# A change to a kernel

A Trainium2 kernel in raw Bass. Each change is traced through the code before it is run; then its result is given, and at the end why.

## The inputs

From the reference program:

~~~python
kernel_name = 'mk_seq_preln_d2_jaxref_r8_3e2ecb'
~~~

The reference program's inputs, by name, type and shape:

~~~text
L0_attn_inputs: float32 [4, 512, 128]
L0_attn_A: float32 [128]
L0_attn_BC: float32 [128, 128]
L0_ffn_wqkv: float32 [2, 128, 1536]
L0_ffn_q_scale: float32 [2, 64]
L0_ffn_k_scale: float32 [2, 64]
L0_ffn_wo: float32 [2, 512, 128]
L0_ffn_ln_g: float32 [2, 128]
L0_ffn_ln_b: float32 [2, 128]
L0_ffn_w1: float32 [2, 128, 682]
L0_ffn_b1: float32 [2, 682]
L0_ffn_w2: float32 [2, 341, 128]
L0_ffn_b2: float32 [2, 128]
L1_attn_Wq: float32 [128, 128]
L1_attn_bq: float32 [128]
L1_attn_Wk: float32 [128, 128]
L1_attn_bk: float32 [128]
L1_attn_Wv: float32 [128, 1024]
L1_attn_bv: float32 [1024]
L1_attn_gamma: float32 [128]
L1_attn_beta: float32 [128]
L1_ffn_gate_w: float32 [128, 32]
L1_ffn_shared_gate_w: float32 [128, 256]
L1_ffn_shared_up_w: float32 [128, 256]
L1_ffn_shared_down_w: float32 [256, 128]
L1_ffn_routed_gate_w: float32 [32, 128, 256]
L1_ffn_routed_up_w: float32 [32, 128, 256]
L1_ffn_routed_down_w: float32 [32, 256, 128]
~~~

## The kernel

This version passes the check below. Parts that the changes do not touch are left out, as marked.

~~~python
import concourse.bass as bass
from concourse import mybir
from contextlib import ExitStack
FP = mybir.dt.float32
BF = mybir.dt.bfloat16
I32 = mybir.dt.int32
U32 = mybir.dt.uint32
ALU = mybir.AluOpType
ACT = mybir.ActivationFunctionType
AX = mybir.AxisListType
P = 128
BATCH, SEQ = 4, 512
TOK = BATCH * SEQ
NT = SEQ // P
TILES = TOK // P
PAIRS = BATCH // 2
EPS = 1e-5
BANK = 512
LAYERS, HEADS, DH, WIN = 2, 8, 64, 64
# ... lines 20 to 28 left out
PARTS = 6
RUNS = ((0, 0, 0, 3), (3, 0, 1, 2), (5, 0, 2, 1))
LEAD = 22
KS = PARTS * DK
NSH = 3
EXP, INTER = 32, 256
IC = INTER // P
SLOT_TILES = TILES + EXP - 1
AHEAD = 4
LOOP_TILES = -(-SLOT_TILES // AHEAD) * AHEAD
# ... lines 39 to 44 stand in the diff
COUNTED = {
    "DVE": ("ln_stats", "ln_mv", "ln_out", "scanned", "x1", "hT_hi", "ssq", "root", "normed", "rot_a", "rotated", "smax", "diffed", "o_rec",
            "o_norm", "y_att", "hs_top", "acted", "y_out"),
# ... lines 48 to 52 left out
def build(nc, A, out):
    with ExitStack() as ctx:
        def sb(name, shape, dt=FP):
            return ctx.enter_context(nc.sbuf_tensor(name, shape, dt))
        def sem(name):
            return ctx.enter_context(nc.semaphore(name))
        region_a = sb("region_a", [P, EXP * 2 * INTER])
        region_d = sb("region_d", [P, EXP * IC * P + 88])
        region_b = sb("region_b", [P, 10400])
        region_r = sb("region_r", [P, 2 * 4096])
        used = {}
        def part(region, width, dt=FP):
            at = used.get(region.name, 0)
            used[region.name] = at + width
            assert used[region.name] <= region.shape[1], (region.name, used[region.name])
            return region[:, at:at + width]
        KZW = WIN + SEQ
        kz = [part(region_a, HP * 2 * KZW).rearrange("p (h z t) -> p h z t", h=HP, z=2) for _ in range(2)]
# ... lines 71 to 77 stand in the diff
        w1 = [part(region_d, 2 * HC * HW).rearrange("p (g c n) -> p g c n", g=2, c=HC) for _ in range(LAYERS)]
        w2 = [part(region_d, HC * P).rearrange("p (c n) -> p c n", c=HC) for _ in range(LAYERS)]
        tab_c, tab_s = (part(region_d, LAYERS * NT * 2 * DH).rearrange("p (l t z d) -> p l t z d", l=LAYERS, t=NT, z=2)
# ... lines 81 to 89 left out
        xr = sb("xr", [P, TILES, P])
        y = [sb(f"y{s}", [P, NT, P]) for s in range(2)]
        hT = [sb(f"hT{s}", [P, SEQ]) for s in range(2)]
        pts = [sb(f"pts{i}", [P, HEADS, P]) for i in range(2)]
# ... lines 94 to 124 left out
        half_st = H1 * SEQ // 2
        qst = [stack(region_b, 0), stack(region_b, half_st), stack(region_r, 0)]
        kst = [stack(region_b, 2 * half_st), stack(region_b, 3 * half_st), stack(region_r, half_st)]
# ... lines 128 to 133 left out
        qk_f = [pts[0][:, i * 4:(i + 1) * 4, :].rearrange("p h q -> p (h q)") for i in range(2)]
# ... lines 135 to 138 left out
        att = y[1]
# ... lines 140 to 147 left out
        arec = sb("arec", [P, 2, 16])
        def part_of(z, r):
            return qk_parts[z][:, 2 - r if z else r, :]
# ... lines 151 to 171 stand in the diff
        actT = [region_r[:, 6912 + i * INTER:6912 + (i + 1) * INTER] for i in range(2)]
        ys = [region_r[:, 7424 + i * P:7424 + (i + 1) * P] for i in range(AHEAD)]
        rmax, rev2, esc, score, slot_f = (region_b[:, 8608 + i * TILES:8608 + (i + 1) * TILES] for i in range(5))
        slot_i = region_b[:, 8688:8704].bitcast(U32)
# ... lines 176 to 183 stand in the diff
        mask_f = region_r[:, 2048:2048 + 2 * P].rearrange("p (m k) -> p m k", m=2)
        ps = ctx.enter_context(nc.psum_tensor("ps", [P, 8 * BANK], FP))
        def bank(n, width=BANK, of=1):
            return ps[:, n * BANK:n * BANK + width * of]
        S = {n: sem(n) for n in (
            "x_in", "small_in", "w_in", "tabs", "idn", "zero_p", "masks",
            "ln_turn", "norm_turn", "v_turn", "ln_stats", "ln_mv", "ln_eps", "ln_rstd", "ln_out",
            "xnT_mm", "scanned", "bc_mm", "x1", "y_in", "yT_mm", "hT_lo", "hT_hi",
            "qk_mm", "v_mm", "squared", "ssq", "ssq_c", "length", "root", "newton", "rnormed", "normed", "rot_a", "rot_bb", "rotated",
            "v_sb", "qkT_mm", "qkT_sb", "s_mm", "smax", "diffed", "pT_mm", "exped", "o_mm",
# ... lines 194 to 197 left out
        T = {n: sem("l1_" + n) for n in (
            "w_in", "wv_in", "wv", "q_bias", "vv", "zero", "ones", "xn_mm", "xn_sb", "qk_mm", "qk_sb", "v_mm", "v_sb", "part", "rest", "parts", "stored",
            "d_mm", "mx", "ms_mm", "ms_part", "ms_sb", "f_mm", "ex", "pv", "at_sb", "sel_mm", "rec", "att", "x3")}
# ... lines 201 to 215 stand in the diff
                step(PASSES - 1, r, True)
        def l1_steps():
            n = BATCH * 16
            for what, b in (("stat", 0), ("pre", 0), ("stat", 1), ("qk", 0), ("sums", 0), ("val", 0), ("pre", 1),
                            ("split", 0), ("load", 0), ("stat", 2), ("qk", 1), ("val", 1), ("split", 1), ("load", 1),
                            ("pre", 2)):
# ... lines 222 to 230 stand in the diff
                    yield "shift", 0, 0
                if m in early:
                    yield *early[m], 0
            for g in range(n):
# ... lines 235 to 238 left out
                if m % 16 == 0 and 16 < m <= n:
                    yield "shift", m // 16 - 1, 0
                if g % 16 == 1 and g > 16:
# ... lines 242 to 252 stand in the diff
            return 2 * l + s
        def ut(l, s, t):
# ... lines 255 to 259 left out
        NLN = 8
# ... lines 261 to 265 left out
        def _(sp):
# ... lines 267 to 273 left out
            for l in range(LAYERS):
                sp.dma_start(wqkv[l], A["wqkv"][l, :, :]).then_inc(S["w_in"], 16)
                sp.dma_start(wo[l], A["wo"][l, :, :].rearrange("(c p) n -> p c n", p=P)).then_inc(S["w_in"], 16)
                sp.dma_start(w1[l], A["w1"][l, :, :, :, :]).then_inc(S["w_in"], 16)
                sp.dma_start(w2[l][0:HW], A["w2"][l, :, :, :].rearrange("c p n -> p c n")).then_inc(S["w_in"], 16)
            for dst, src in ((wq, A["wq"]), (wk, A["wk"]), (gb1[:, :], A["gb1"]), (bqk[:, :], A["bqk"]),
# ... lines 280 to 286 stand in the diff
                for l in range(LAYERS):
                    for s in range(2):
                        sp.wait_ge(S["v_sb"], after(it, NUT, ut(l, s, 3) + 1))
                        sp.sem_inc(S["v_turn"], 1)
# ... lines 291 to 305 left out
            for what, b, i in l1_steps():
                k, g = b % 3, 16 * b + i
                if what == "probs" and g % 3 == 1 and chunks:
                    kind, e0 = chunks.pop(0)
                    sp.wait_ge(T["ex"], g)
                    if (kind, e0) == ("gu", 28):
                        sp.wait_ge(T["pv"], 8 * (BATCH - 1))
                        sp.wait_ge(T["v_sb"], BATCH)
                    if kind == "gu":
# ... lines 315 to 321 stand in the diff
                        sp.dma_start(dst, src).then_inc(M["w_in"], 16)
                if what == "load" and b == 2:
                    sp.wait_ge(T["wv"], 1)
                if what == "split":
                    if b:
                        sp.wait_ge(st_in[(b - 1) % 3], 16 * 2 * len(RUNS) * ((b - 1) // 3 + 1))
                    for z in range(2):
                        sp.wait_ge(T["parts"], 2 * b + z + 1)
# ... lines 330 to 339 left out
                if what == "shift":
                    sp.wait_ge(T["ms_sb"], b + 1)
                    for j in range(NSH):
                        sp.dma_start(qst[k][KS + j:KS + j + 1, :, :].rearrange("p h (q t) -> p (h q) t", q=NT),
# ... lines 344 to 366 stand in the diff
                sp.dma_start(rows, xr[:, b * NT:(b + 1) * NT, :]).then_inc(S["stored"], 16)
            for r in range(AHEAD):
                sp.wait_ge(xs_in[r], 16 * (PASSES + (r < XT)))
            sp.wait_ge(S["stored"], 16 * BATCH)
        @block.gpsimd
        def _(pool):
            g = nc.gpsimd
            for name in COUNTED["Pool"]:
                pool.sem_inc(S[name], 1)
            g.memset(zeros, 0.0).then_inc(M["zeros"], 1)
# ... lines 377 to 445 left out
            for what, b, i in l1_steps():
                if what == "stat":
# ... lines 448 to 451 left out
                    g.tensor_tensor(var_eps[:, 0:NT], var_eps[:, 0:NT], eps[:, 0:NT], ALU.mult).then_inc(T["vv"], 1)
                    pool.wait_ge(T["vv"], 2 * b + 2)
                    g.tensor_tensor(var_eps[:, 0:NT], var_eps[:, 0:NT], mv[:, :, 1], ALU.add).then_inc(S["ln_eps"], 1)
                    pool.wait_ge(S["ln_eps"], after(PAIRS, NLN, n + 1))
                    g.tensor_tensor(rstd[:, :], var_eps[:, 0:NT], neg_half[:, 0:NT], ALU.pow).then_inc(S["ln_rstd"], 1)
                if (what, b) == ("stat", 0):
                    for k in range(3):
                        if k == 2:
                            pool.wait_ge(M["zeroed"], 16)
                        g.memset(z_pad(v1[k]), 0.0).then_inc(T["zero"], 1)
# ... lines 462 to 472 stand in the diff
                        g.tensor_tensor(qk_f[z], qk_f[z], part_of(z, 0), ALU.subtract).then_inc(T["rest"], 1)
# ... lines 474 to 479 stand in the diff
                    g.tensor_tensor(var_eps[:, 0:NT], mv[:, :, 1], eps[:, 0:NT], ALU.add).then_inc(S["ln_eps"], 1)
# ... lines 481 to 497 stand in the diff
            for name in COUNTED["ACT"]:
                a.sem_inc(S[name], 1)
            a.wait_ge(S["small_in"], 9 * 16)
            with a.Fori(0, PAIRS) as it:
                for l in range(LAYERS):
                    def lower_half(s):
                        a.wait_ge(S["yT_mm"], after(it, NU, unit(l, s) + 1))
                        act_(hT[s][0:64, :], ps[0:64, 5 * BANK:6 * BANK], ACT.Copy).then_inc(S["hT_lo"], 1)
# ... lines 506 to 546 left out
                    for m in range(2 * HC):
                        n = HC * unit(l, 0) + m
                        a.wait_ge(S["up_mm"], after(it, HC * NU, n + 1))
                        a.wait_ge(S["acted"], after(it, HC * NU, n))
                        act_(gel[:, :], ps[0:HW, ((5, 1)[m % 2]) * BANK:((5, 1)[m % 2] + 1) * BANK], ACT.Gelu,
# ... lines 552 to 557 stand in the diff
                if what == "pre":
                    a.wait_ge(T["xn_mm"], b + 1)
# ... lines 560 to 563 left out
                if what == "qk":
                    a.wait_ge(T["qk_mm"], b + 1)
                    if b:
                        a.wait_ge(T["parts"], 2 * b)
# ... lines 568 to 577 left out
                if what == "probs":
                    a.wait_ge(T["f_mm"], 16 * b + i + 1)
                    if 8 * b + i // 2 - 1 > 0:
                        a.wait_ge(T["pv"], 8 * b + i // 2 - 1)
                    dst = pt[(i // 2) % 2][:, (i % 2) * 2:(i % 2) * 2 + 2, :].rearrange("p h t -> p (h t)")
                    act_(dst, bank(l1_bank[what, b, i], of=2), ACT.Exp).then_inc(T["ex"], 1)
                if (what, i) == ("probs", 10) or what == "end":
                    hg = int(what == "end")
                    a.wait_ge(T["pv"], 8 * b + 4 * (hg + 1))
# ... lines 587 to 602 stand in the diff
                    a.wait_ge(M["gu_mm"], j - 1)
                act_(xsT[t % 2], bank(t % 2)[:, 0:P], ACT.Copy).then_inc(M["xT_sb"], 1)
            def gate_sb(t, j):
                a.wait_ge(M["gu_mm"], j + 1)
                if not (isinstance(j, int) and j < 2):
                    a.wait_ge(M["r_act"], j - 1)
                act_(silu_r[t % 2], bank(2 + t % 2)[:, 0:INTER], ACT.Silu).then_inc(M["r_silu"], 1)
            def back_sb(t, j):
                a.wait_ge(M["actT_mm"], j + 1)
# ... lines 612 to 625 left out
        def _(v):
# ... lines 627 to 665 left out
            with v.Fori(0, PAIRS) as it:
# ... lines 667 to 678 left out
                for l in range(LAYERS):
# ... lines 680 to 686 left out
                    def normalise(u):
                        t, n = u % NT, UT * l + u
                        qk = bank((n % 2) * 2, of=2)
# ... lines 690 to 713 left out
                    def scores_out(u):
                        n = UT * l + u
                        sc = bank((n % 2) * 2, of=2).rearrange("p (h k) -> p h k", h=HEADS)
# ... lines 717 to 786 left out
                    for m in range(1, 2 * HC):
                        gated_l0(m)
# ... lines 789 to 794 stand in the diff
                xb = xr[:, b * NT:(b + 1) * NT, :]
                if what == "stat":
                    if b:
                        v.wait_ge(S["ln_out"], after(PAIRS, NLN, b))
# ... lines 799 to 833 left out
                if what == "end":
# ... lines 835 to 839 left out
                    d.tensor_tensor(att[:, :, :].rearrange("p t c -> p (t c)").rearrange("p (b j g) -> p b j g", b=2, j=16),
                                    o[:, :, :, 0:VG], arec[:, :, :].unsqueeze(3).to_broadcast([P, 2, 16, VG]), ALU.mult)\
                     .then_inc(T["att"], 1)
                    v.wait_ge(T["att"], b + 1)
                    xb = xr[:, b * NT:(b + 1) * NT, :]
                    d.tensor_tensor(xb, xb, att[:, :, :], ALU.add).then_inc(T["x3"], 1)
                if what == "rstat":
                    v.wait_ge(T["x3"], b + 1)
                    v.wait_ge(S["ln_out"], after(PAIRS, NLN, BATCH + b))
                    norm_stats(PAIRS, BATCH + b, xb)
                if what == "rpre":
# ... lines 851 to 885 stand in the diff
                                 consts[:, EXP:EXP + TILES].unsqueeze(1).to_broadcast([P, EXP, TILES]), ALU.is_gt))
            link(d.tensor_reduce(ntile, m1.rearrange("p (e k) -> p e k", e=EXP), AX.X, ALU.add))
            link(d.tensor_tensor_scan(incl, ones_f[:, :], ntile, 0.0, ALU.mult, ALU.add))
            link(d.tensor_tensor(base_e, incl, ntile, ALU.subtract))
            link(d.scalar_tensor_tensor(out=te(m1), in0=base_e.unsqueeze(1).to_broadcast([P, TILES, EXP]), scalar=float(P),
                                        in1=te(bank(0)), op0=ALU.mult, op1=ALU.add))
# ... lines 892 to 914 stand in the diff
                    v.wait_ge(M["actT_mm"], j - 1)
                d.tensor_tensor(act_r[t % 2], silu_r[t % 2], bank(2 + t % 2)[:, INTER:2 * INTER], ALU.mult)\
                 .then_inc(M["r_act"], 1)
            def dve_step(i, r, last):
# ... lines 919 to 932 stand in the diff
        def _(pe):
            mm, tr = nc.tensor.matmul, nc.tensor.transpose
            for name in COUNTED["PE"]:
                pe.sem_inc(S[name], 1)
# ... lines 937 to 939 left out
            pe.wait_ge(S["w_in"], 8 * 16)
# ... lines 941 to 1113 left out
            def pair_of_banks(what, b, i, reader):
                at = l1_bank[what, b, i] // 2
                pe.wait_ge(*ring[at])
                ring[at] = reader
                return 2 * at
            def values1(b, i):
                hg, kt = i // 4, i % 4
                pe.wait_ge(T["ex"], 16 * b + 2 * i + 2)
                if kt == 0:
                    if b:
                        pe.wait_ge(T["att"], b)
                    if i == 0:
                        pe.wait_ge(T["v_sb"], b + 1)
                for h in range(4):
                    last = mm(ps[32 * h:32 * (h + 1), (6 + hg) * BANK:(7 + hg) * BANK],
# ... lines 1129 to 1136 stand in the diff
                    for t in range(NT):
                        last = tr(bank(n0)[:, t * P:(t + 1) * P], z1[:, t, :], ident[:, :])
                    last.then_inc(T["xn_mm"], 1)
                if what == "qk":
                    n0 = pair_of_banks(what, b, i, (T["part"], 4 * b + 2))
                    pe.wait_ge(T["xn_sb"], b + 1)
                    mm(bank(n0), wq, xn1[:, :], start=True, stop=True)
                    mm(bank(n0 + 1), wk, xn1[:, :], start=True, stop=True).then_inc(T["qk_mm"], 1)
                if what == "val":
                    n0 = pair_of_banks(what, b, i, (T["v_sb"], b + 1))
# ... lines 1147 to 1150 left out
                if what == "max":
                    n0 = pair_of_banks(what, b, i, (T["mx"], 16 * b + i + 1))
# ... lines 1153 to 1159 left out
                if what == "shift":
                    n0 = pair_of_banks(what, b, i, (T["ms_sb"], b + 1))
                    pe.wait_ge(T["mx"], 16 * (b + 1))
                    tr(ps[0:H1 * NT, n0 * BANK:n0 * BANK + P], mneg[b % 2][:, :], ident[:, :]).then_inc(T["ms_mm"], 1)
# ... lines 1164 to 1170 stand in the diff
                        last = mm(bank(n0 + j), kst[k][0:KS + NSH, h0 + j, kt * P:(kt + 1) * P],
                                  qst[k][0:KS + NSH, h0 + j, :], start=True, stop=True)
                    last.then_inc(T["f_mm"], 1)
                    if i % 2 == 0 and (b or i):
                        values1(*divmod(8 * b + i // 2 - 1, 8))
                if what == "rpre":
                    n0 = pair_of_banks(what, b, i, (M["hT_sb"], b + 1))
                    pe.wait_ge(S["ln_out"], after(PAIRS, NLN, BATCH + b + 1))
                    for t in range(NT):
# ... lines 1180 to 1186 stand in the diff
                        c0 = b * SEQ + t * P
                        last = mm(bank(n0)[:, t * EXP:(t + 1) * EXP], hT_m[:, c0:c0 + P], gate_w, start=True, stop=True)
                    last.then_inc(M["logits"], 1)
# ... lines 1190 to 1199 left out
                                last = mm(dst, cols[:, :, l], sel[:, par, :].rearrange("p (j g) -> p j g", j=2),
                                          start=True, stop=True)
                    last.then_inc(T["sel_mm"], 1)
# ... lines 1203 to 1227 stand in the diff
                rest = TILES - 1 - t
                mm(bank(0)[:, (t + 1) * EXP:].rearrange("p (t e) -> p t e", e=EXP), ones_b,
                   hot[:, t, :].unsqueeze(1).to_broadcast([P, rest, EXP]), start=False, stop=True,
                   skip_group_check=True)
# ... lines 1232 to 1239 stand in the diff
            def expert_of(t, i):
                return pe.value_load(exp_of[0:1, bass.ds(i * AHEAD + t, 1)], min_val=0, max_val=EXP - 1)
            def gate_up(t, i, e):
                pe.wait_ge(M["xT_sb"], i * AHEAD + t + 1)
                mm(bank(2 + t % 2), xsT[t % 2], wgu[:, bass.ds(e, 1), :].rearrange("p a n -> p (a n)"),
                   start=True, stop=True).then_inc(M["gu_mm"], 1)
            def gated_T(t, i):
                pe.wait_ge(M["r_act"], i * AHEAD + t + 1)
# ... lines 1248 to 1276 left out
def rotary_tables(np):
# ... lines 1278 to 1285 left out
    sc = np.power(base[None, :], power[:, None]).astype(f)
    sc = np.concatenate([sc, sc], -1)
# ... lines 1288 to 1291 left out
    def lay(x):
        return np.ascontiguousarray(x.reshape(NT, P, 2, DH).transpose(1, 0, 2, 3).astype(f))
# ... lines 1294 to 1300 stand in the diff
        for j in range(2):
            for g in range(VG + 1):
# ... lines 1303 to 1359 left out
~~~

## The check

Each version is built for the chip and then run in the instruction-level simulator with its race detector on. The run must end, and the outputs must be finite and agree with the reference within bounds. A version can fail by a data race, a semaphore race, a deadlock, NaN or inf, wrong values, a read of memory that it has not written, or a refusal by the build. The simulator fills memory that was never written with NaN and refuses most reads of bytes that still belong to an earlier tile.

## Change 1, to the kernel above

~~~diff
--- before.py
+++ after.py
@@ -39,6 +39,7 @@
 PASSES = LOOP_TILES // AHEAD
 UP, XT, BACK = 2, 3, 1
 SLOT_ROWS = (LOOP_TILES + AHEAD) * P
+ROW = P + 1
 NEG = -1e30
 def after(it, per_pair, n):
     return it * per_pair + max(n, 0) + 1
@@ -71,7 +72,7 @@
         v_al = [part(region_a, NT * HEADS * VW).rearrange("p (t h d) -> p t h d", t=NT, h=HEADS) for _ in range(2)]
         sq = part(region_a, 2 * INNER)
         hnT = [part(region_a, SEQ), sq[:, 0:SEQ]]
-        ZEROS = 416
+        ZEROS = 4 * ROW
         zeros = part(region_a, ZEROS)
         wqkv = [part(region_d, 3 * INNER) for _ in range(LAYERS)]
         wo = [part(region_d, 4 * P).rearrange("p (c n) -> p c n", c=4) for _ in range(LAYERS)]
@@ -151,21 +152,23 @@
         parts_dram = nc.dram_tensor("parts_dram", (2, 3, P, SEQ), BF).ap()
         wgu = region_a[:, :].rearrange("p (e n) -> p e n", e=EXP)
         wd = region_d[:, 0:EXP * IC * P].rearrange("p (e c n) -> p e c n", e=EXP, c=IC)
-        h_m = region_b[:, half_st:2 * half_st].rearrange("p (t c) -> p t c", t=TILES)
+        rows_m = region_b[:, half_st:half_st + TILES * ROW].rearrange("p (t c) -> p t c", t=TILES)
+        h_m = rows_m[:, :, 0:P]
         hT_m = region_b[:, 3 * half_st:4 * half_st]
-        lg_sb = y[0][:, :, :].rearrange("p t c -> p (t c)")
         sg, su = region_r[:, 0:256], region_r[:, 256:512]
         sd = region_r[:, 512:768].rearrange("p (c n) -> p c n", c=IC)
-        consts, tri_f = region_r[:, 768:896], region_r[:, 896:1024]
-        tri = region_r[:, 1024:1088].bitcast(BF)
-        ones_b = region_r[:, 1088:1152].bitcast(BF)
-        hot = region_r[:, 1152:1408].bitcast(BF).rearrange("p (t e) -> p t e", t=TILES)
-        silu_s = [region_b[:, 4096 + i * 512:4608 + i * 512] for i in range(2)]
+        consts, tri_f = region_r[:, 768:896 + TILES], region_r[:, 896 + TILES:1024 + TILES]
+        tri = region_r[:, 1040:1104].bitcast(BF)
+        ones_b = region_r[:, 1104:1168].bitcast(BF)
+        slot_id = region_r[:, 1168:1168 + AHEAD].bitcast(U32)
+        hot = region_r[:, 1184:1440].bitcast(BF).rearrange("p (t e) -> p t e", t=TILES)
+        silu_s = qk_f
         act_s = [region_b[:, at:at + 1024].rearrange("p (c t) -> p c t", c=IC) for at in (5120, 9344)]
         y_g = region_b[:, 0:2048].rearrange("p (t c) -> p t c", t=TILES)
         m1, m2 = region_r[:, 2048:2560], region_r[:, 2560:3072]
         m3 = region_r[0:1, 3072:3072 + (LOOP_TILES + AHEAD) * EXP]
-        xs_in_sb = [region_r[:, 5120 + i * P:5120 + (i + 1) * P] for i in range(AHEAD)]
+        rows_in = [pts[1][:, :, :].rearrange("p h q -> p (h q)")[:, i * ROW:(i + 1) * ROW] for i in range(AHEAD)]
+        xs_in_sb = [rows_in[i][:, 0:P] for i in range(AHEAD)]
         xsT = [region_r[:, 5632 + i * P:5632 + (i + 1) * P] for i in range(2)]
         silu_r = [region_r[:, 5888 + i * INTER:5888 + (i + 1) * INTER] for i in range(2)]
         act_r = [region_r[:, 6400 + i * INTER:6400 + (i + 1) * INTER] for i in range(2)]
@@ -176,8 +179,8 @@
         ntile, incl, base_e = (region_b[:, 8704 + i * EXP:8704 + (i + 1) * EXP] for i in range(3))
         exp_of_f = region_b[0:1, 8800:8800 + LOOP_TILES + AHEAD]
         exp_of = region_b[0:1, 8864:8864 + LOOP_TILES + AHEAD].bitcast(I32)
-        xs_dram = nc.dram_tensor("xs_dram", (SLOT_ROWS, P), FP).ap()
-        ys_dram = nc.dram_tensor("ys_dram", (LOOP_TILES * P, P), FP).ap()
+        xs_dram = nc.dram_tensor("xs_dram", (SLOT_ROWS, ROW), FP).ap()
+        y_dram = nc.dram_tensor("y_dram", (1 + TOK, P), FP).ap()
         base_c = region_r[:, 0:NT * 2 * DH].rearrange("p (t z d) -> p t z d", t=NT, z=2)
         base_s = region_r[:, 512:1024].rearrange("p (t z d) -> p t z d", t=NT, z=2)
         scales = region_r[:, 1024:1024 + LAYERS * 4 * DH].rearrange("p (l c z d) -> p l c z d", l=LAYERS, c=2, z=2)
@@ -201,15 +204,17 @@
         st_in = [sem(f"l1_st_in{i}") for i in range(3)]
         sh_in = [sem(f"l1_sh_in{i}") for i in range(3)]
         M = {n: sem("moe_" + n) for n in (
-            "zeros", "zeroed", "w_gu", "w_d", "w_in", "w_gate", "lg_sb", "tri", "hT_mm", "hT_sb", "logits", "step", "rmax", "esc", "hot",
+            "zeros", "zeroed", "w_gu", "w_d", "w_in", "w_gate", "lg_used", "tri", "hT_mm", "hT_sb", "logits", "step", "rmax", "esc", "hot",
             "rank_mm", "slots", "scaled", "up_mm", "silu", "acted", "down_mm", "x4s", "scattered",
-            "sp_turn", "xT_mm", "xT_sb", "gu_mm", "r_silu", "r_act", "actT_mm", "actT_sb", "y_mm", "y_sb", "x4")}
+            "sp_turn", "pool_turn", "ids", "xT_mm", "xT_sb", "gu_mm", "r_silu", "r_act", "actT_mm", "actT_sb", "y_mm", "y_sb", "x4")}
         xs_in = [sem(f"moe_xs_in{i}") for i in range(AHEAD)]
         gathered = [sem(f"moe_gathered{i}") for i in range(BATCH)]
         ys_out = [sem(f"moe_ys_out{i}") for i in range(AHEAD)]
         block = ctx.enter_context(nc.Block())
         def experts(engine, step):
-            with engine.Fori(0, PASSES - 1) as i:
+            for r in range(AHEAD):
+                step(0, r, False)
+            with engine.Fori(1, PASSES - 1) as i:
                 for r in range(AHEAD):
                     step(i, r, False)
             for r in range(AHEAD):
@@ -222,9 +227,9 @@
                 yield what, b, 0
             early = {1: ("qk", 2), 3: ("val", 2), 4: ("split", 2), 5: ("load", 2), 6: ("stat", 3), 8: ("pre", 3),
                      10: ("qk", 3), 12: ("split", 3)}
-            late = {17: (("load", 3), ("val", 3)), 35: (("rstat", 0),), 36: (("rpre", 0),), 37: (("rstat", 1),),
-                    38: (("route", 0), ("rpre", 1)), 40: (("route", 1),), 51: (("rstat", 2),), 53: (("rpre", 2),),
-                    55: (("route", 2),)}
+            late = {17: (("load", 3), ("val", 3)), 50: (("rstat", 0),), 51: (("rpre", 0),), 52: (("rstat", 1),),
+                    53: (("route", 0), ("rpre", 1)), 54: (("rstat", 2),), 55: (("route", 1), ("rpre", 2)),
+                    57: (("route", 2), ("scale", 0)), 59: (("scale", 1),), 60: (("scale", 2),)}
             for m in range(LEAD):
                 yield "max", m // 16, m % 16
                 if m == 16:
@@ -242,11 +247,16 @@
                     yield "end", g // 16 - 1, 0
                 for what, b in late.get(g, ()):
                     yield what, b, 0
-            for what in ("end", "rstat", "rpre", "route"):
-                yield what, BATCH - 1, 0
+            last = BATCH - 1
+            for step in (("end", last, 0), ("s_up", 0, 0), ("rstat", last, 0), ("s_up", 0, 1), ("rpre", last, 0),
+                         ("s_down", 0, 0), ("s_up", 1, 0), ("route", last, 0), ("s_up", 1, 1), ("s_down", 1, 0)):
+                yield step
+        SHARED_EARLY = 2 * IC
+        def up_banks(n):
+            return 2 + 2 * (n % 2) if n >= SHARED_EARLY else l1_bank["s_up", n // IC, n % IC]
         l1_bank, turn = {}, 0
         for what, b, i in l1_steps():
-            if what in ("pre", "qk", "val", "max", "shift", "probs", "rpre", "route"):
+            if what in ("pre", "qk", "val", "max", "shift", "probs", "rpre", "route", "s_up"):
                 l1_bank[what, b, i] = 2 * (turn % 3)
                 turn += 1
         def unit(l, s):
@@ -280,7 +290,7 @@
                              (sel[:, :, :], A["sel"])):
                 sp.dma_start(dst, src).then_inc(T["w_in"], 16)
             sp.wait_ge(M["zeros"], 1)
-            n_z = SLOT_ROWS // ZEROS
+            n_z = SLOT_ROWS // P * ROW // ZEROS
             sp.dma_start(xs_dram.rearrange("(p r) c -> p (r c)", p=P).rearrange("p (n z) -> p n z", z=ZEROS),
                          zeros.unsqueeze(1).to_broadcast([P, n_z, ZEROS])).then_inc(M["zeroed"], 16)
             with sp.Fori(0, PAIRS) as it:
@@ -315,7 +325,7 @@
                         sp.dma_start(wgu[:, e0:e0 + 2, :], A["wgu"][:, e0:e0 + 2, :]).then_inc(M["w_gu"], 16)
                     else:
                         sp.dma_start(wd[:, e0:e0 + 8, :, :], A["wd"][:, e0:e0 + 8, :, :]).then_inc(M["w_d"], 16)
-                if what == "probs" and g == 52:
+                if what == "probs" and g == 49:
                     sp.wait_ge(T["f_mm"], 48)
                     for dst, src in ((consts, A["consts"]), (tri_f, A["tri"]), (sg, A["sg"]), (su, A["su"]),
                                      (sd, A["sd"].rearrange("(c p) n -> p c n", p=P))):
@@ -344,23 +354,26 @@
                                      shift_p[:, j, :]).then_inc(sh_in[k], 16)
             sp.wait_ge(M["scattered"], 16 * TILES)
             for r in range(AHEAD):
-                sp.dma_start(xs_in_sb[r], xs_dram[r * P:(r + 1) * P, :]).then_inc(xs_in[r], 16)
-            for r in range(AHEAD):
-                sp.sem_inc(ys_out[r], 16)
+                sp.dma_start(rows_in[r], xs_dram[r * P:(r + 1) * P, :]).then_inc(xs_in[r], 16)
             for t in range(XT):
                 sp.wait_ge(M["xT_mm"], t + 1)
-                sp.dma_start(xs_in_sb[t], xs_dram[(t + AHEAD) * P:(t + AHEAD + 1) * P, :]).then_inc(xs_in[t], 16)
+                sp.wait_ge(M["ids"], t + 1)
+                sp.dma_start(rows_in[t], xs_dram[(t + AHEAD) * P:(t + AHEAD + 1) * P, :]).then_inc(xs_in[t], 16)
             def sp_step(i, r, last):
-                row = (i * AHEAD + r) * P
                 if not last:
                     sp.wait_ge(M["xT_mm"], i * AHEAD + r + XT + 1)
                     sp.sem_inc(M["sp_turn"], 1)
+                    sp.wait_ge(M["ids"], i * AHEAD + r + XT + 1)
+                    sp.sem_inc(M["sp_turn"], 1)
                     t = (r + XT) % AHEAD
-                    sp.dma_start(xs_in_sb[t], xs_dram[bass.ds(row + (XT + AHEAD) * P, P), :]).then_inc(xs_in[t], 16)
-                sp.wait_ge(M["y_sb"], i * AHEAD + r + 3)
-                sp.sem_inc(M["sp_turn"], 1)
-                sp.dma_start(ys_dram[bass.ds(row, P), :], ys[r]).then_inc(ys_out[r], 16)
+                    row = (i * AHEAD + r + XT + AHEAD) * P
+                    sp.dma_start(rows_in[t], xs_dram[bass.ds(row, P), :]).then_inc(xs_in[t], 16)
             experts(sp, sp_step)
+            for r in range(AHEAD):
+                sp.wait_ge(ys_out[r], 16 * PASSES)
+            for b in range(BATCH):
+                rows = y_dram[1 + b * SEQ:1 + (b + 1) * SEQ, :].rearrange("(t p) c -> p t c", p=P)
+                sp.dma_start(y_g[:, b * NT:(b + 1) * NT, :], rows).then_inc(gathered[b], 16)
             for b in range(BATCH):
                 sp.wait_ge(M["x4"], b + 1)
                 rows = out[b * SEQ:(b + 1) * SEQ, :].rearrange("(t p) c -> p t c", p=P)
@@ -462,11 +475,6 @@
                     pool.wait_ge(T["zero"], 3)
                     for k in range(3):
                         g.memset(v1[k][:, :, :, VG:VG + 1], 1.0).then_inc(T["zero"], 1)
-                if (what, b) == ("split", 1):
-                    pool.wait_ge(S["ln_rstd"], after(PAIRS, NLN, 3))
-                    for k in range(3):
-                        g.memset(kst[k][KS:KS + NSH, :, :], 1.0).then_inc(T["ones"], 1)
-                        pool.wait_ge(T["ones"], k + 1)
                 if what == "split":
                     for z in range(2):
                         pool.wait_ge(T["part"], 4 * b + z + 1)
@@ -474,6 +482,11 @@
                     for z in range(2):
                         pool.wait_ge(T["part"], 4 * b + z + 3)
                         g.tensor_tensor(part_of(z, 2), qk_f[z], part_of(z, 1), ALU.subtract).then_inc(T["parts"], 1)
+                if what == "split" and b == 2:
+                    pool.wait_ge(T["parts"], 2 * (b + 1))
+                    for k in range(3):
+                        g.memset(kst[k][KS:KS + NSH, :, :], 1.0).then_inc(T["ones"], 1)
+                        pool.wait_ge(T["ones"], k + 1)
                 if what == "rstat":
                     n = BATCH + b
                     pool.wait_ge(S["ln_mv"], after(PAIRS, NLN, n + 1))
@@ -481,17 +494,32 @@
                     pool.wait_ge(S["ln_eps"], after(PAIRS, NLN, n + 1))
                     g.tensor_tensor(rstd[:, :], var_eps[:, 0:NT], neg_half[:, 0:NT], ALU.pow).then_inc(S["ln_rstd"], 1)
             pool.wait_ge(M["slots"], 1)
-            pool.wait_ge(M["scaled"], 1)
+            pool.wait_ge(M["scaled"], BATCH)
             pool.wait_ge(M["zeroed"], 16)
             for t in range(TILES):
                 g.indirect_dma_start(out=xs_dram[:, :], out_offset=bass.IndirectOffsetOnAxis(ap=slot_i[:, t:t + 1], axis=0),
-                                     in_=h_m[:, t, :], in_offset=None).then_inc(M["scattered"], 16)
-            for r in range(AHEAD):
-                pool.wait_ge(ys_out[r], 16 * (PASSES + 1))
-            for t in range(TILES):
-                g.indirect_dma_start(out=y_g[:, t, :], out_offset=None, in_=ys_dram[:, :],
-                                     in_offset=bass.IndirectOffsetOnAxis(ap=slot_i[:, t:t + 1], axis=0))\
-                 .then_inc(gathered[t // NT], 16)
+                                     in_=rows_m[:, t, :], in_offset=None).then_inc(M["scattered"], 16)
+            def number(t, i):
+                pool.wait_ge(xs_in[t % AHEAD], i * 16 + 16 * (t // AHEAD + 1))
+                pool.sem_inc(M["pool_turn"], 1)
+                g.tensor_copy(slot_id[:, t % AHEAD:t % AHEAD + 1], rows_in[t % AHEAD][:, P:ROW]).then_inc(M["ids"], 1)
+            for t in range(XT):
+                number(t, 0)
+            def pool_step(i, r, last):
+                if not last or r + XT < AHEAD:
+                    before = (r - 1) % AHEAD
+                    if r or not isinstance(i, int) or i:
+                        pool.wait_ge(ys_out[before], i * 16 + 16 * (r > 0))
+                        pool.sem_inc(M["pool_turn"], 1)
+                    number(r + XT, i)
+                pool.wait_ge(M["ids"], i * AHEAD + r + 1)
+                pool.sem_inc(M["pool_turn"], 1)
+                pool.wait_ge(M["y_sb"], i * AHEAD + r + 3)
+                pool.sem_inc(M["pool_turn"], 1)
+                g.indirect_dma_start(out=y_dram[:, :],
+                                     out_offset=bass.IndirectOffsetOnAxis(ap=slot_id[:, r:r + 1], axis=0),
+                                     in_=ys[r], in_offset=None).then_inc(ys_out[r], 16)
+            experts(pool, pool_step)
         @block.scalar
         def _(a):
             act_ = nc.scalar.activation
@@ -552,6 +580,11 @@
                              bias=b1[:, l, 1, m % HC:m % HC + 1]).then_inc(S["gelued"], 1)
                         if m == HC - 1:
                             normed_sb(1)
+            def silu(n):
+                a.wait_ge(M["up_mm"], n + 1)
+                if n >= 2:
+                    a.wait_ge(M["acted"], n - 1)
+                act_(silu_s[n % 2], bank(up_banks(n)), ACT.Silu).then_inc(M["silu"], 1)
             a.wait_ge(T["w_in"], 5 * 16)
             a.wait_ge(T["q_bias"], 1)
             for what, b, i in l1_steps():
@@ -587,16 +620,16 @@
                     if b:
                         a.wait_ge(T["sel_mm"], b)
                     act_(at_sb[hg], bank(6 + hg), ACT.Copy).then_inc(T["at_sb"], 1)
+                if what == "route":
+                    a.wait_ge(M["rmax"], b + 1)
+                    act_(esc[:, b * NT:(b + 1) * NT], rmax[:, b * NT:(b + 1) * NT], ACT.Exp, scale=-1.0).then_inc(M["esc"], 1)
+                if what == "s_up":
+                    silu(IC * b + i)
                 if what == "rpre":
                     a.wait_ge(M["hT_mm"], b + 1)
                     act_(hT_m[:, b * SEQ:(b + 1) * SEQ], bank(l1_bank[what, b, i]), ACT.Copy).then_inc(M["hT_sb"], 1)
-            a.wait_ge(M["rmax"], 1)
-            act_(esc, rmax, ACT.Exp, scale=-1.0).then_inc(M["esc"], 1)
-            for n in range(BATCH * IC):
-                a.wait_ge(M["up_mm"], n + 1)
-                if n >= 2:
-                    a.wait_ge(M["acted"], n - 1)
-                act_(silu_s[n % 2], bank(2 + 2 * (n % 2)), ACT.Silu).then_inc(M["silu"], 1)
+            for n in range(SHARED_EARLY, BATCH * IC):
+                silu(n)
             def tokens_sb(t, j):
                 a.wait_ge(M["xT_mm"], j + 1)
                 if not (isinstance(j, int) and j < 2):
@@ -789,6 +822,51 @@
                         if m == HC:
                             y_out(0)
                     y_out(1)
+            steps = [0]
+            def link(ins):
+                steps[0] += 1
+                ins.then_inc(M["step"], 1)
+                v.wait_ge(M["step"], steps[0])
+            def choose(b, at):
+                def te(x):
+                    return x.rearrange("p (t e) -> p t e", t=NT)
+                tiles = slice(b * NT, (b + 1) * NT)
+                n, lg = NT * EXP, te(ps[:, at:at + NT * EXP])
+                top = rmax[:, tiles]
+                if b == 0:
+                    v.wait_ge(M["w_in"], 5 * 16)
+                d.tensor_reduce(top, lg, AX.X, ALU.max).then_inc(M["rmax"], 1)
+                v.wait_ge(M["rmax"], b + 1)
+                d.tensor_tensor(te(m1[:, 0:n]), lg, top.unsqueeze(2).to_broadcast([P, NT, EXP]), ALU.is_equal)\
+                 .then_inc(M["lg_used"], 1)
+                v.wait_ge(M["lg_used"], b + 1)
+                link(d.tensor_tensor(te(m2[:, 0:n]), te(m1[:, 0:n]),
+                                     consts[:, 0:EXP].unsqueeze(1).to_broadcast([P, NT, EXP]), ALU.mult))
+                link(d.tensor_reduce(rev2[:, tiles], te(m2[:, 0:n]), AX.X, ALU.max))
+                d.tensor_tensor(hot[:, tiles, :], te(m2[:, 0:n]), rev2[:, tiles].unsqueeze(2).to_broadcast([P, NT, EXP]),
+                                ALU.is_equal).then_inc(M["hot"], 1)
+                v.wait_ge(M["hot"], b + 1)
+            def scale_rows(b):
+                tiles = slice(b * NT, (b + 1) * NT)
+                sc = score[:, tiles]
+                v.wait_ge(M["esc"], b + 1)
+                link(d.tensor_scalar(sc, esc[:, tiles], 1.0, None, ALU.add))
+                link(d.reciprocal(sc, sc))
+                v.wait_ge(M["hT_mm"], b + 1)
+                d.tensor_copy(rows_m[:, tiles, P:ROW], consts[:, P + b * NT:P + (b + 1) * NT].unsqueeze(2))
+                d.tensor_tensor(h_m[:, tiles, :], h_m[:, tiles, :], sc.unsqueeze(2).to_broadcast([P, NT, P]), ALU.mult)\
+                 .then_inc(M["scaled"], 1)
+            def gate_s(n):
+                b, c = n // IC, n % IC
+                v.wait_ge(M["silu"], n + 1)
+                if b >= 2 and c == 0:
+                    v.wait_ge(M["down_mm"], b - 1)
+                at = up_banks(n) + 1
+                d.tensor_tensor(act_s[b % 2][:, c, :], silu_s[n % 2], bank(at), ALU.mult).then_inc(M["acted"], 1)
+            def add_s(b):
+                v.wait_ge(M["down_mm"], b + 1)
+                xb = xr[:, b * NT:(b + 1) * NT, :]
+                d.tensor_tensor(xb, xb, bank(6).rearrange("p (t c) -> p t c", t=NT), ALU.add).then_inc(M["x4s"], 1)
             v.wait_ge(T["w_in"], 5 * 16)
             d.tensor_scalar(bqk[:, 0:1], bqk[:, 0:1], DK ** -0.5, None, ALU.mult).then_inc(T["q_bias"], 1)
             for what, b, i in l1_steps():
@@ -851,35 +929,22 @@
                     if b == 0:
                         v.wait_ge(T["f_mm"], 32)
                         v.wait_ge(T["xn_mm"], BATCH)
+                        v.wait_ge(M["w_in"], 5 * 16)
+                        d.memset(ones_b, 1.0)
+                        d.tensor_copy(tri, tri_f).then_inc(M["tri"], 1)
                     norm_apply(PAIRS, BATCH + b, xb, h_m[:, b * NT:(b + 1) * NT, :])
+                if what == "s_up":
+                    gate_s(IC * b + i)
+                if what == "s_down":
+                    add_s(b)
+                if what == "scale":
+                    scale_rows(b)
                 if what == "route":
                     v.wait_ge(M["logits"], b + 1)
-                    n = NT * EXP
-                    at = l1_bank[what, b, i] * BANK
-                    d.tensor_copy(lg_sb[:, b * n:(b + 1) * n], ps[:, at:at + n]).then_inc(M["lg_sb"], 1)
-            v.wait_ge(M["w_in"], 5 * 16)
-            d.memset(ones_b, 1.0)
-            d.tensor_copy(tri, tri_f).then_inc(M["tri"], 1)
-            steps = [0]
-            def link(ins):
-                steps[0] += 1
-                ins.then_inc(M["step"], 1)
-                v.wait_ge(M["step"], steps[0])
+                    choose(b, l1_bank[what, b, i] * BANK)
             def te(x):
                 return x.rearrange("p (t e) -> p t e", t=TILES)
-            v.wait_ge(M["lg_sb"], BATCH)
-            v.wait_ge(T["pv"], 8 * BATCH)
-            lg = te(lg_sb)
-            d.tensor_reduce(rmax, lg, AX.X, ALU.max).then_inc(M["rmax"], 1)
-            v.wait_ge(M["rmax"], 1)
-            link(d.tensor_tensor(te(m1), lg, rmax.unsqueeze(2).to_broadcast([P, TILES, EXP]), ALU.is_equal))
-            link(d.tensor_tensor(te(m2), te(m1), consts[:, 0:EXP].unsqueeze(1).to_broadcast([P, TILES, EXP]), ALU.mult))
-            link(d.tensor_reduce(rev2, te(m2), AX.X, ALU.max))
-            d.tensor_tensor(hot, te(m2), rev2.unsqueeze(2).to_broadcast([P, TILES, EXP]), ALU.is_equal).then_inc(M["hot"], 1)
-            v.wait_ge(M["esc"], 1)
-            link(d.tensor_scalar(score, esc, 1.0, None, ALU.add))
-            link(d.reciprocal(score, score))
-            d.tensor_tensor(h_m, h_m, score.unsqueeze(2).to_broadcast([P, TILES, P]), ALU.mult).then_inc(M["scaled"], 1)
+            scale_rows(BATCH - 1)
             v.wait_ge(M["rank_mm"], 1)
             cnt = bank(1)[:, 0:EXP]
             link(d.tensor_tensor(m1.rearrange("p (e k) -> p e k", e=EXP), cnt.unsqueeze(2).to_broadcast([P, EXP, TILES]),
@@ -892,23 +957,19 @@
             link(d.tensor_tensor(te(m2), te(m1), hot, ALU.mult))
             link(d.tensor_reduce(slot_f, te(m2), AX.X, ALU.add))
             d.tensor_copy(slot_i, slot_f).then_inc(M["slots"], 1)
+            for n in range(SHARED_EARLY, SHARED_EARLY + 2):
+                gate_s(n)
+            add_s(SHARED_EARLY // IC)
             nst = LOOP_TILES + AHEAD
             m3v = m3.rearrange("p (j e) -> p j e", e=EXP)
             link(d.tensor_tensor(m3v, consts[0:1, EXP + TILES:EXP + TILES + nst].unsqueeze(2).to_broadcast([1, nst, EXP]),
                                  incl[0:1, :].unsqueeze(1).to_broadcast([1, nst, EXP]), ALU.is_ge))
             link(d.tensor_reduce(exp_of_f, m3v, AX.X, ALU.add))
             d.tensor_scalar(exp_of, exp_of_f, float(EXP - 1), None, ALU.min).then_inc(M["slots"], 1)
-            for b in range(BATCH):
+            for b in range(SHARED_EARLY // IC + 1, BATCH):
                 for c in range(IC):
-                    n = IC * b + c
-                    v.wait_ge(M["silu"], n + 1)
-                    if b >= 2 and c == 0:
-                        v.wait_ge(M["down_mm"], b - 1)
-                    d.tensor_tensor(act_s[b % 2][:, c, :], silu_s[n % 2], bank(3 + 2 * (n % 2)), ALU.mult)\
-                     .then_inc(M["acted"], 1)
-                v.wait_ge(M["down_mm"], b + 1)
-                xb = xr[:, b * NT:(b + 1) * NT, :]
-                d.tensor_tensor(xb, xb, bank(6).rearrange("p (t c) -> p t c", t=NT), ALU.add).then_inc(M["x4s"], 1)
+                    gate_s(IC * b + c)
+                add_s(b)
             def gated(t, j):
                 v.wait_ge(M["r_silu"], j + 1)
                 if not (isinstance(j, int) and j < 2):
@@ -919,14 +980,14 @@
                 if not last or r + UP < AHEAD:
                     gated(r + UP, i * AHEAD + r + UP)
                 v.wait_ge(M["y_mm"], i * AHEAD + r + 1)
-                v.wait_ge(ys_out[r], i * 16 + 16)
+                v.wait_ge(M["ids"], i * AHEAD + r + 1)
                 d.tensor_copy(ys[r], bank(6 + r % 2)[:, 0:P]).then_inc(M["y_sb"], 1)
             v.sem_inc(M["y_sb"], 2)
             for t in range(UP):
                 gated(t, t)
             experts(v, dve_step)
             for b in range(BATCH):
-                v.wait_ge(gathered[b], 16 * NT)
+                v.wait_ge(gathered[b], 16)
                 xb = xr[:, b * NT:(b + 1) * NT, :]
                 d.tensor_tensor(xb, xb, y_g[:, b * NT:(b + 1) * NT, :], ALU.add).then_inc(M["x4"], 1)
         @block.tensor
@@ -1129,8 +1190,28 @@
                               v1[b % 3][:, kt, 4 * hg + h, :], pt[i % 2][:, h, :], start=(kt == 0), stop=(kt == NT - 1),
                               skip_group_check=True)
                 last.then_inc(T["pv"], 1)
+            def shared_up(n, n0):
+                c, b = n % IC, n // IC
+                for z, w in enumerate((sg, su)):
+                    last = mm(bank(n0 + z), w[:, c * P:(c + 1) * P], hT_m[:, b * SEQ:(b + 1) * SEQ], start=True, stop=True)
+                last.then_inc(M["up_mm"], 1)
+            def shared_down(b):
+                pe.wait_ge(M["acted"], IC * (b + 1))
+                if b:
+                    pe.wait_ge(M["x4s"], b)
+                else:
+                    pe.wait_ge(T["att"], BATCH)
+                for t in range(NT):
+                    for c in range(IC):
+                        last = mm(bank(6)[:, t * P:(t + 1) * P], act_s[b % 2][:, c, t * P:(t + 1) * P], sd[:, c, :],
+                                  start=(c == 0), stop=(c == IC - 1))
+                last.then_inc(M["down_mm"], 1)
             for what, b, i in l1_steps():
                 k = b % 3
+                if what == "s_up":
+                    shared_up(IC * b + i, pair_of_banks(what, b, i, (M["acted"], IC * b + i + 1)))
+                if what == "s_down":
+                    shared_down(b)
                 if what == "pre":
                     n0 = pair_of_banks(what, b, i, (T["xn_sb"], b + 1))
                     pe.wait_ge(S["ln_out"], after(PAIRS, NLN, b + 1))
@@ -1164,7 +1245,7 @@
                 if what == "probs":
                     n0 = pair_of_banks(what, b, i, (T["ex"], 16 * b + i + 1))
                     if i == 0:
-                        pe.wait_ge(T["ones"], 3)
+                        pe.wait_ge(T["ones"], min(b, 2) + 1)
                         pe.wait_ge(sh_in[k], 16 * NSH * (b // 3 + 1))
                     kt, h0 = (i % 8) // 2, 4 * (i // 8) + 2 * (i % 2)
                     for j in range(2):
@@ -1180,7 +1261,7 @@
                         last = tr(bank(n0)[:, t * P:(t + 1) * P], h_m[:, b * NT + t, :], ident[:, :])
                     last.then_inc(M["hT_mm"], 1)
                 if what == "route":
-                    n0 = pair_of_banks(what, b, i, (M["lg_sb"], b + 1))
+                    n0 = pair_of_banks(what, b, i, (M["lg_used"], b + 1))
                     pe.wait_ge(M["w_gate"], 16)
                     pe.wait_ge(M["hT_sb"], b + 1)
                     for t in range(NT):
@@ -1203,25 +1284,8 @@
             pe.wait_ge(T["x3"], BATCH)
             pe.wait_ge(M["w_in"], 5 * 16)
             pe.wait_ge(T["ex"], 16 * BATCH)
-            def shared(b):
-                for c in range(IC):
-                    n = IC * b + c
-                    if n >= 2:
-                        pe.wait_ge(M["acted"], n - 1)
-                    for z, w in enumerate((sg, su)):
-                        last = mm(bank(2 + 2 * (n % 2) + z), w[:, c * P:(c + 1) * P], hT_m[:, b * SEQ:(b + 1) * SEQ],
-                                  start=True, stop=True)
-                    last.then_inc(M["up_mm"], 1)
-                pe.wait_ge(M["acted"], IC * (b + 1))
-                if b:
-                    pe.wait_ge(M["x4s"], b)
-                for t in range(NT):
-                    for c in range(IC):
-                        last = mm(bank(6)[:, t * P:(t + 1) * P], act_s[b % 2][:, c, t * P:(t + 1) * P], sd[:, c, :],
-                                  start=(c == 0), stop=(c == IC - 1))
-                last.then_inc(M["down_mm"], 1)
             pe.wait_ge(M["tri"], 1)
-            pe.wait_ge(M["hot"], 1)
+            pe.wait_ge(M["hot"], BATCH)
             hot_all = hot.rearrange("p t e -> p (t e)")
             mm(bank(0), tri, hot_all, start=True, stop=True, skip_group_check=True)
             for t in range(TILES - 1):
@@ -1232,8 +1296,11 @@
             for t in range(TILES):
                 last = mm(bank(1)[:, 0:EXP], ones_b, hot[:, t, :], start=(t == 0), stop=(t == TILES - 1))
             last.then_inc(M["rank_mm"], 1)
-            for b in range(BATCH):
-                shared(b)
+            for b in range(SHARED_EARLY // IC, BATCH):
+                for n in range(IC * b, IC * (b + 1)):
+                    pe.wait_ge(M["acted"], n - 1)
+                    shared_up(n, up_banks(n))
+                shared_down(b)
             def tokens_T(t, i):
                 pe.wait_ge(xs_in[t % AHEAD], i * 16 + 16 * (t // AHEAD + 1))
                 tr(bank(t % 2)[:, 0:P], xs_in_sb[t % AHEAD], ident[:, :]).then_inc(M["xT_mm"], 1)
@@ -1294,7 +1361,8 @@
     return lay(c), lay(s)
 def routing_constants(np):
     row = np.concatenate([EXP - np.arange(EXP), P * np.arange(TILES), np.arange(P - EXP - TILES)])
-    return np.ascontiguousarray(np.broadcast_to(row.astype(np.float32), (P, P)))
+    ids = 1 + P * np.arange(TILES)[None, :] + np.arange(P)[:, None]
+    return np.concatenate([np.broadcast_to(row, (P, P)), ids], 1).astype(np.float32)
 def selector(np):
     sel = np.zeros((P, 2, 2, VG + 1), np.float32)
     for par in range(2):
~~~

### Trace

1. Hunks in order.
- `ROW` = 129; `ZEROS` 416 → 516.
- `rows_m` adds an id column; `consts` is 144 wide; `tri`, `ones_b`, `hot` move; `slot_id`, `rows_in` (in `pts[1]`) are new; `silu_s = qk_f`.
- `xs_dram` rows are 129 wide; `y_dram` replaces `ys_dram`.
- Semaphores `lg_used`, `pool_turn`, `ids`; `experts` peels pass 0.
- `late` retimed; `s_up`, `s_down`, `scale` steps; `up_banks`.
- SP: `n_z`, consts load at g 49, waits on `ids`, `y_g` loads; the pre-increment of `ys_out` goes.
- Pool: the `kst` ones memset moves to `("split", 2)`; `number`; scatter of `ys`.
- ACT: `silu`, Exp per batch.
- DVE: `choose`, `scale_rows`, `gate_s`, `add_s`; `dve_step` waits on `ids` instead of `ys_out`.
- PE: `shared_up`, `shared_down`; the `ones` wait becomes `min(b, 2) + 1`; `hot` waits for 4.
- Host: ids appended to the constants.

2. Shapes. `SLOT_TILES` = 47, `LOOP_TILES` = 48, `PASSES` = 12, `SLOT_ROWS` = 6656. Each partition holds 52 × 129 = 6708 values, and `n_z` = 6708 // 516 = 13 exactly. `rows_in` takes 516 of the 1024 columns of `pts[1]`. In `region_r`: `consts` 768–912, `tri_f` 912–1040, `tri` 1040–1104, `ones_b` 1104–1168, `slot_id` 1168–1172, `hot` 1184–1440, all disjoint. `zeros` grows by 100 columns of `region_a`; `HP`, `VW` and `INNER` are left out, so that total cannot be formed. The old layout gives `half_st` = 2048, so `rows_m` ends at 4112, 16 columns into the `kst[0]` stack that starts at 4096.

3. Do the writes of `h_m` past 4096 meet readers of `kst[0]`? Batch 3 has k = 0 and reads `kst[0]` through g 48–63. Only tile 15 crosses: it starts at 2048 + 15 × 129 = 3983 and ends at 4112. It is written at `("rpre", 3)` after `v.wait_ge(T["x3"], b + 1)`, which follows the attention of batch 3. Tiles 0–14 lie in `qst[1]`, covered by `v.wait_ge(T["f_mm"], 32)`. Closed.

4. The `ones` memset. The old code filled all three `kst[k][KS:KS + NSH]` at `("split", 1)` behind `pool.wait_ge(S["ln_rstd"], after(PAIRS, NLN, 3))`; PE waited for 3. Now the fill stands at `("split", 2)`, which comes at m = 4 of the lead loop, before any `probs`, so no cycle arises. Increments come in order k = 0, 1, 2, each followed by `pool.wait_ge(T["ones"], k + 1)`. PE at b = 0, 1, 2, 3 waits for 1, 2, 3, 3 and reads k = 0, 1, 2, 0: each value covers its stack. The dropped `ln_rstd` wait is implied by `("stat", 2)` standing earlier on Pool with the waits on ACT's `part` after it. The loads into `kst` are left out.

5. `ids` and `rows_in`. `number(t, 0)` for t = 0, 1, 2 waits `xs_in[t]` ≥ 16 and lifts `ids` to 3. `pool_step(i, r)` numbers tile 4i + r + 3 and waits `xs_in` ≥ 16i + 16((r + 3) // 4 + 1): i = 0, r = 0 gives 16 on slot 3; r = 1 gives 32 on slot 0, the load of tile 4. SP refills a slot after `xT_mm` and `ids` reach tile + 1, so both readers are done. In the last pass only r = 0 numbers tile 47; `ids` ends at 48, the largest wait. `slot_id[(r - 1) % 4]` is rewritten after `pool.wait_ge(ys_out[before], ...)`: at (1, 0) `ys_out[3]` ≥ 16, the scatter of tile 3. These agree. The fp32 to uint32 copy has both operands in SBUF, which GpSimd may access.

6. Reuse of `ys[r]` without the `ys_out` wait on DVE. Tile j = 4i + r waits `ids` ≥ j + 1, so `number(j)` has run. It ran in the Pool step of tile j − 3, after the wait on the scatter of tile j − 4, which read the same `ys[r]`. For j = 4 that is step (0, 1) with `ys_out[0]` ≥ 16; for j = 47 step (11, 0) with `ys_out[3]` ≥ 176. The chain holds, and it has no cycle, since tile j needs only the copy of tile j − 4.

7. The scatter into `y_dram`. Where do padding slots go? `xs_dram` is zero-filled over all 129 columns, so an empty slot carries id 0, while tokens carry 1 to 2048. The loop runs 48 × 128 = 6144 slots for 2048 tokens, so 4096 slots write row 0. The Trainium skill (DMA: Bandwidth & Descriptors) states that repeated scatter indices within one DMA leave one writer's data; row 0 is never read back, so values are unharmed. Are two scatters ordered with each other? The scatter of tile j is issued after waits on `ys_out` of tile j − 1: `pool.wait_ge(ys_out[before], i * 16 + 16 * (r > 0))` precedes it in the same step. That holds while the `if not last or r + XT < AHEAD` branch runs.

8. The last pass. With `last` true and `XT` = 3, the branch runs only for r = 0. Steps (11, 1), (11, 2), (11, 3) skip the `ys_out[before]` wait; they wait on `ids` and on `y_sb` only. `y_sb` for tile 45 comes from DVE, whose `ids` ≥ 46 goes back to the scatter of tile 41, not 44. So the scatters of tiles 44–47 go to `y_dram[:, :]` with no completion wait between them. Tile 47 lies beyond `SLOT_TILES`, and 32 experts of about 64 tokens fill about 32 tiles, so tiles 44–47 are padding and all four write row 0. The same skill page states that two DMAs on one queue are not ordered and that only the completion semaphore orders them. These are four unordered writes to the same DRAM bytes.

9. Remaining places. `silu_s = qk_f` is last used at `("split", 3)`; `s_up` follows `("end", 3)`, whose matmuls depend on that split. Early `s_up` banks name `M["acted"]` as reader, covering Silu and gate. After the loop `mm(bank(0), ...)` follows `pe.wait_ge(M["acted"], 4)` in `shared_down(1)` and `hot` ≥ 4. `m1`, `m2` (2048–3072 of `region_r`) fall in `kst[2]`; `choose(0)` waits `w_in`, issued after `f_mm` ≥ 48. Bank 6 in `shared_down(0)` waits `T["att"]` ≥ 4. In `scale_rows` the id copy has no increment of its own; the PSUM page gives VectorE's queue as strict FIFO, and `scaled` rides on the next instruction, which leaves a small doubt. The `y_g` loads follow `ys_out` ≥ 192 on all four.

10. Weighing. Counts, shapes and waits agree, with no deadlock or unwritten read in the printed lines. The one open fault is step 8: the scatters of tiles 44–47 write row 0 of `y_dram` with no wait among them, on every schedule. Values stay right, so only the race detector can object. The forecast is a data race on DRAM; the doubt is whether writes to that row by indirect DMAs are counted, in which case the version would otherwise pass.

Verdict before the run: it fails with a data race (chance of passing: 42 in 100).

### Result

The version failed with a data race.

~~~text
RaceCondition: Single-core race (core 0)
WRITE(y_dram) without proper synchronization with prior op WRITE(y_dram) that updates moe_ys_out0 to 192, but this WRITE only waited on moe_ys_out0 >= 176. Both are SDMA packets (numbered per (queue, engine) ring, over the whole run, in the order their producers registered them): prior is packets on SWDGE queue 0 (qPoolDynamic) engines 0,1,2,3,4,5,6,7,8,9,10,11,12,13,14,15 (#60 on engine 0); current is packets on SWDGE queue 0 (qPoolDynamic) engines 0,1,2,3,4,5,6,7,8,9,10,11,12,13,14,15 (#61 on engine 0): the two DMAs spray these bytes over their engines differently (or the simulator does not  [cut]
Prior Instruction I-1200 :  PL DMACopy out=[dt.float32@y_dram_set:[[128, 2049], [1, 128]]] in=[dt.float32@region_r_set+7424:[[8192, 128], [1, 128]], dt.uint32@region_r_set+1168:[[8192, 128], [1, 1]], R[Pool_last_index_1198]] queue=qPoolDynamic mode=Copy oob_is_err=True cce_op=AluOpType.bypass single_packet=False ant_dge_precooked=False  update:S[moe_ys_out0]+=16
Current Instruction I-1207 :  PL DMACopy out=[dt.float32@y_dram_set:[[128, 2049], [1, 128]]] in=[dt.float32@region_r_set+7552:[[8192, 128], [1, 128]], dt.uint32@region_r_set+1169:[[8192, 128], [1, 1]], R[Pool_last_index_1205]] queue=qPoolDynamic mode=Copy oob_is_err=True cce_op=AluOpType.bypass single_packet=False ant_dge_precooked=False  update:S[moe_ys_out1]+=16
~~~

## Trying a fix

Step 8 found this. The prior write, I-1200, is tile 44's scatter, raising `moe_ys_out0` to 192; the current one, I-1207, is tile 45's, which waited only for 176. The repair must wait on `ys_out[before]` in steps (11, 1) to (11, 3) too. The message is cut.

~~~diff
--- before.py
+++ after.py
@@ -507,9 +507,9 @@
                 number(t, 0)
             def pool_step(i, r, last):
+                before = (r - 1) % AHEAD
+                if r or not isinstance(i, int) or i:
+                    pool.wait_ge(ys_out[before], i * 16 + 16 * (r > 0))
+                    pool.sem_inc(M["pool_turn"], 1)
                 if not last or r + XT < AHEAD:
-                    before = (r - 1) % AHEAD
-                    if r or not isinstance(i, int) or i:
-                        pool.wait_ge(ys_out[before], i * 16 + 16 * (r > 0))
-                        pool.sem_inc(M["pool_turn"], 1)
                     number(r + XT, i)
                 pool.wait_ge(M["ids"], i * AHEAD + r + 1)
~~~

Every scatter after tile 0 now follows the full count of the one before. Steps (11, 1), (11, 2) and (11, 3) wait for 192 on `ys_out[0]`, `ys_out[1]` and `ys_out[2]`, each raised by a scatter already issued, so no cycle arises. `number` keeps its condition and `ids` still ends at 48. No storage is added. The remaining risk is a fault behind the first one, in the `y_g` loads or the final sums. Chance of passing: 88 in 100.

The patched version passed the check.

The run confirms the patch as a whole: the race is gone, and no second fault shows in the `y_g` loads or the final sums. It cures the fault for the check by real order and keeps the change's design. It gives up only the overlap that the last three scatters could have with the one before each. The patched version was not run on a chip. No other printed place needs the same mend.

## Why change 1 failed

The rule comes from the Trainium skill (DMA: Bandwidth & Descriptors): DMAs on one queue are unordered in their writes, and the completion semaphore supplies the order. Before the change the stores went to disjoint rows of `ys_dram`, so none needed to wait for the one before it. The overlapping bytes are likely row 0 alone, which the code never loads back, so a chip's output would likely be unharmed (not run).

On a chip. Only the checker objects to this; by the code and the pages no harm to the result on a chip follows (not run).

The trace in hindsight. The forecast before the run was right, and step 8 decided it. The doubt of step 10 is settled: the detector counts indirect writes to `y_dram`. Step 8 estimated the padding tiles from about 64 tokens per expert; the message does not name the row. Steps 2 to 4 and 9 rested partly on left-out lines (the widths `HP`, `VW` and `INNER`, the `stack` helper, the `kst` loads, the `end` matmuls). The id copy in `scale_rows` without its own increment, doubted in step 9, stands unchanged in the patched version, so the detector accepts it; the chip is not run.

To carry over. When a wait on the previous DMA's completion semaphore sits inside a prefetch branch that the peeled last pass skips, run the last pass by hand and check whether consecutive DMAs to shared DRAM rows, such as a dump row for padding, are still chained.
